# A change to a kernel

A Trainium2 kernel in Tile. Each change is traced through the code before it is run; then its result is given, and at the end why.

## The kernel

This version passes the check below. Parts that the changes do not touch are left out, as marked.

~~~python
from contextlib import ExitStack
import numpy as np
import concourse.bacc as bacc
import concourse.bass as bass
import concourse.tile as tile
from concourse import mybir
from concourse._compat import with_exitstack
from concourse.bass_utils import run_bass_kernel_spmd
from concourse.masks import make_causal_mask, make_identity
F32 = mybir.dt.float32
F16 = mybir.dt.float16
F32R = mybir.dt.float32r
BF16 = mybir.dt.bfloat16
FP8 = mybir.dt.float8e4
I32 = mybir.dt.int32
AF = mybir.ActivationFunctionType
ALU = mybir.AluOpType
AX = mybir.AxisListType
P = 128
C = 256
CK = C // P
BLK = 512
TT = BLK // P
D0 = 64
NH = 16
DK = 16
HG = 4
NG = NH // HG
# ... lines 29 to 57 stand in the diff
    tc: tile.TileContext,
    x_in: bass.AP,
    wqk0T: bass.AP,
    bqk0: bass.AP,
    wv0T: bass.AP,
    bv0: bass.AP,
    wo0T: bass.AP,
    bo0: bass.AP,
    wfT: bass.AP,
    bf: bass.AP,
    wqkv1T: bass.AP,
    wo1T: bass.AP,
    wrT: bass.AP,
    wkT: bass.AP,
    wvT: bass.AP,
    mu: bass.AP,
    cosd: bass.AP,
    sind: bass.AP,
    out: bass.AP,
):
    nc = tc.nc
    B, T, _ = x_in.shape
    NB = T // BLK
    PSUM = bass.MemoryType.PSUM
    const = ctx.enter_context(tc.tile_pool(name="const", bufs=1))
# ... lines 83 to 89 stand in the diff
    ident_b = const.tile([P, P], BF16, name="ident_b")
    make_identity(nc, ident_b)
    ident_h = const.tile([P, P], F16, name="ident_h")
    make_identity(nc, ident_h)
    mask_b = const.tile([P, P], BF16, name="mask_b")
    make_causal_mask(nc, mask_b, mask_val=NEG)
    maskT_b = const.tile([P, P], BF16, name="maskT_b")
    nc.gpsimd.memset(maskT_b, 0.0)
    nc.gpsimd.affine_select(
        out=maskT_b, in_=maskT_b, pattern=[[1, P]], compare_op=ALU.is_ge,
        fill=NEG, base=0, channel_multiplier=-1,
    )
    mhalf = const.tile([P, TT], F32, name="mhalf")
    nc.gpsimd.memset(mhalf, -0.5)
    def load_w(ap, name, cols):
        t = const.tile([P, CK, cols], F32, name=name)
        nc.sync.dma_start(t, ap.rearrange("(k p) n -> p k n", p=P))
        return t
    def load_row(ap, name, cols):
        t = const.tile([P, cols], F32, name=name)
        nc.sync.dma_start(t, ap.partition_broadcast(P))
        return t
    def load_x(b, qb):
        t = work.tile([P, TT, C], F32, tag="x", name=f"x_{b}_{qb}", bufs=3)
        nc.sync.dma_start(
            t, x_in[b, qb * BLK : (qb + 1) * BLK, :].rearrange("(t p) c -> p t c", p=P)
        )
        return t
    order = [(b, qb) for b in range(B) for qb in range(NB)]
    xs = {order[0]: load_x(*order[0])}
    wqk0 = load_w(wqk0T, "wqk0", 4 * D0)
    wv0 = load_w(wv0T, "wv0", D0)
# ... lines 122 to 133 stand in the diff
    wk = load_w(wkT, "wk", C)
    wv = load_w(wvT, "wv", C)
    mu_sb = const.tile([P, 2, CK], F32, name="mu_sb")
    nc.sync.dma_start(mu_sb, mu)
    omu_sb = const.tile([P, 2, CK], F32, name="omu_sb")
    nc.vector.tensor_scalar(omu_sb, mu_sb, -1.0, 1.0, ALU.mult, ALU.add)
    cos_sb = const.tile([P, T // P, DK // 2], F32, name="cos_sb")
    nc.sync.dma_start(cos_sb, cosd)
    sin_sb = const.tile([P, T // P, DK // 2], F32, name="sin_sb")
    nc.sync.dma_start(sin_sb, sind)
    nsin_sb = const.tile([P, T // P, DK // 2], F32, name="nsin_sb")
    nc.vector.tensor_scalar_mul(nsin_sb, sin_sb, -1.0)
    wf16 = const.tile([P, CK, C], F16, name="wf16")
    wcf, wce, wcm = (
        work.tile([P, CK * C], F32, tag="w2", name=f"wc{i}", bufs=W2) for i in range(3)
    )
    nc.sync.dma_start(
        wcf.rearrange("p (k n) -> p k n", k=CK), wfT.rearrange("(k p) n -> p k n", p=P)
    )
    nc.vector.tensor_scalar(wcf, wcf, 448.0, -448.0, ALU.min, ALU.max)
    nc.vector.tensor_scalar(
        wce.bitcast(I32), wcf.bitcast(I32), 0x7F800000, None, ALU.bitwise_and
    )
    nc.vector.tensor_scalar(wcm, wce, 2.0**-6, 1.5 * 2.0**20, ALU.max, ALU.mult)
    nc.vector.tensor_tensor(wcf, wcf, wcm, ALU.add)
    nc.vector.tensor_tensor(
        wf16.rearrange("p k n -> p (k n)"), wcf, wcm, ALU.subtract
    )
    pads = []
    for i in range(3):
        t = const.tile([P, TT, HG, SLOT], F32R, name=f"pad{i}")
        nc.gpsimd.memset(t.bitcast(F32), 0.0)
        pads.append(t)
    ones = const.tile([P, P], F32R, name="ones")
# ... lines 168 to 226 stand in the diff
                pt[:, t * P : (t + 1) * P],
                pad[:, t, :, :].rearrange("p h s -> p (h s)").bitcast(F32), ident,
            )
        sh = work.tile([P, BLK], F32R, tag="sh", name=name, bufs=3)
# ... lines 231 to 264 stand in the diff
        va = kv.tile([P, TT, D0 + 1], F32, tag="v0", name=f"v_{tag}", bufs=NB)
        nc.vector.tensor_tensor(
            va[:, :, :D0],
            pv[:, : TT * D0].rearrange("p (t d) -> p t d", t=TT),
            bv_bc[:, None, :].to_broadcast([P, TT, D0]),
            ALU.add,
# ... lines 271 to 343 stand in the diff
                rs = small.tile([P, 1], F32, tag="rs0", name=f"rs_{tag}_{t}")
                nc.vector.reciprocal(rs, o[:, C : C + 1])
# ... lines 346 to 547 stand in the diff
        nat = pt.rearrange("p (t h s) -> p t h s", t=TT, h=HG)
        rs = small.tile([P, TT, HG], F32, tag="rs1", name=f"rs_{tag}")
        nc.vector.reciprocal(rs, nat[:, :, :, DK])
        nc.vector.tensor_tensor(
            cn[:, :, g * HG * DK : (g + 1) * HG * DK].rearrange("p t (h d) -> p t h d", h=HG),
            nat[:, :, :, :DK],
# ... lines 554 to 676 stand in the diff
    )
    ang = np.outer(np.arange(T, dtype=np.float32), theta.astype(np.float32))
    lay = lambda a: np.ascontiguousarray(
        a.astype(np.float32).reshape(T // P, P, DK // 2).transpose(1, 0, 2)
    )
    return lay(np.cos(ang)), lay(np.sin(ang))
def kernel(**inputs):
    a = {n: np.asarray(v) for n, v in inputs.items()}
    x = a["L0_attn_y_all"]
    B, T, _ = x.shape
    cos, sin = _rope_tables(T)
    def T_(*names):
        return np.concatenate([a[n].T for n in names], axis=1)
    cols = lambda v: v.reshape(CK, P).T
    given = {
        "x": x,
        "wqk0T": T_("L0_attn_Wq", "L0_attn_Wq", "L0_attn_Wk", "L0_attn_Wk"),
        "bqk0": np.stack(
            [np.concatenate([a[n], a[n]]) for n in ("L0_attn_bq", "L0_attn_bk")], axis=1
# ... lines 696 to 699 left out
        "bo0": a["L0_attn_bo"],
        "wfT": T_("L0_ffn_weight"),
        "bf": a["L0_ffn_bias"],
        "wqkv1T": T_("L1_attn_W_Q", "L1_attn_W_K", "L1_attn_W_V"),
        "wo1T": T_("L1_attn_W_O"),
        "wrT": T_("L1_ffn_W_r"),
        "wkT": T_("L1_ffn_W_k"),
        "wvT": T_("L1_ffn_W_v"),
        "mu": np.stack([cols(a["L1_ffn_mu_r"]), cols(a["L1_ffn_mu_k"])], axis=1),
        "cosd": cos,
        "sind": sin,
    }
    nc = bacc.Bacc("TRN2", target_bir_lowering=False, num_devices=1)
    arrays, args = {}, []
    for name, v in given.items():
        v = np.ascontiguousarray(v)
        arrays[f"in_{name}"] = v
        args.append(
            nc.dram_tensor(
                f"in_{name}", v.shape, mybir.dt.from_np(v.dtype), kind="ExternalInput"
# ... lines 720 to 726 stand in the diff
~~~

## The check

Each version is built for the chip and then run in the instruction-level simulator with its race detector on. The run must end, and the outputs must be finite and agree with the reference within bounds. A version can fail by a data race, a semaphore race, a deadlock, NaN or inf, wrong values, a read of memory that it has not written, or a refusal by the build. The simulator fills memory that was never written with NaN and refuses most reads of bytes that still belong to an earlier tile. Tile gives a tile its slot at its first write; tiles of one tag take their slots in the order in which the code first writes them, while other ready work may be reordered; a deadlock over slots is found when the kernel is built.

## Change 1, to the kernel above

~~~diff
--- before.py
+++ after.py
@@ -29,29 +29,15 @@
 SLOT = 32
 LN_EPS = 1e-5
 NEG = -1e30
-W2, W4, PT = 8, 5, 4
-def weave(main, *sides):
-    gen, n = main
-    done = [0] * len(sides)
-    live = [True] * len(sides)
-    step = 0
-    for _ in gen:
-        step += 1
-        for i, (g, m, over) in enumerate(sides):
-            want = -(-m * step // max(over, 1))
-            while live[i] and done[i] < want:
-                try:
-                    next(g)
-                except StopIteration:
-                    live[i] = False
-                done[i] += 1
-    for i, (g, _, _) in enumerate(sides):
-        if live[i]:
-            for _ in g:
-                pass
-def chain(*gens):
-    for g in gens:
-        yield from g
+W2, W4, PT = 10, 4, 4
+def turns(*gens):
+    live = list(gens)
+    while live:
+        for g in list(live):
+            try:
+                yield next(g)
+            except StopIteration:
+                live.remove(g)
 @with_exitstack
 def seq_kernel(
     ctx: ExitStack,
@@ -83,7 +69,7 @@
     kv = ctx.enter_context(tc.tile_pool(name="kv", bufs=NB + 1))
     work = ctx.enter_context(tc.tile_pool(name="work", bufs=2))
     small = ctx.enter_context(tc.tile_pool(name="small", bufs=4))
-    ps = ctx.enter_context(tc.tile_pool(name="ps", bufs=3, space=PSUM))
+    ps = ctx.enter_context(tc.tile_pool(name="ps", bufs=6, space=PSUM))
     pav = ctx.enter_context(tc.tile_pool(name="pav", bufs=2, space=PSUM))
     ident = const.tile([P, P], F32, name="ident")
     make_identity(nc, ident)
@@ -122,12 +108,12 @@
     bqk = const.tile([P, 2], F32, name="bqk")
     nc.sync.dma_start(bqk, bqk0)
     bv_bc = load_row(bv0, "bv_bc", D0)
-    bo_bc = load_row(bo0, "bo_bc", C)
     bf_bc = load_row(bf, "bf_bc", C)
     wo0 = const.tile([D0 + 1, C + 1], F32, name="wo0")
     nc.gpsimd.memset(wo0, 0.0)
     nc.gpsimd.memset(wo0[D0 : D0 + 1, C : C + 1], 1.0)
     nc.sync.dma_start(wo0[:D0, :C], wo0T)
+    nc.sync.dma_start(wo0[D0 : D0 + 1, :C], bo0.rearrange("(o c) -> o c", o=1))
     wqkv1 = load_w(wqkv1T, "wqkv1", 3 * C)
     wo1 = load_w(wo1T, "wo1", C)
     wr = load_w(wrT, "wr", C)
@@ -168,59 +154,76 @@
     nc.gpsimd.memset(ones.bitcast(F32), 0.0)
     for h in range(HG):
         nc.gpsimd.memset(ones[h * SLOT : h * SLOT + 2, :].bitcast(F32), 1.0)
-    def sc_tile(name, dtype=F32):
-        return ps.tile([P, 2, BLK], dtype, tag="sc", name=name)
-    def bank(name):
+    parts = []
+    for src, name in ((ident_b, "ident_p"), (mask_b, "mask_p"), (maskT_b, "maskT_p")):
+        t = const.tile([P, HG, P], BF16, name=name)
+        for h in range(HG):
+            for v in range(HG):
+                nc.sync.dma_start(
+                    t[h * SLOT : (h + 1) * SLOT, v, :], src[v * SLOT : (v + 1) * SLOT, :]
+                )
+        parts.append(t)
+    ident_p, mask_p, maskT_p = parts
+    def bank(name, dtype=F32):
+        cols = BLK * (2 if dtype == F16 else 1)
+        return ps.tile([P, cols], dtype, tag="sc", name=name)
+    def avbank(name):
         return pav.tile([P, BLK], F32, tag="av", name=name)
-    def half(name, dtype=F32):
+    def w2(name, dtype=F32):
         return work.tile([P, BLK], dtype, tag="w2", name=name, bufs=W2)
-    def layernorm(x, dst, tag):
-        mv = small.tile([P, TT, 2], F32, tag="mv", name=f"mv_{tag}")
-        for t in range(TT):
-            st = small.tile([P, 6], F32, tag="st", name=f"st_{tag}_{t}")
-            nc.vector.bn_stats(st, x[:, t, :])
-            nc.vector.bn_aggr(mv[:, t, :], st)
-            if t == 1:
-                yield
-        v = small.tile([P, TT], F32, tag="v", name=f"v_{tag}")
-        nc.gpsimd.tensor_scalar(v, mv[:, :, 1], LN_EPS, None, ALU.add)
-        y = small.tile([P, TT], F32, tag="y", name=f"y_{tag}")
-        nc.gpsimd.tensor_tensor(y, v, mhalf, ALU.pow)
-        yield
-        for t in range(TT):
-            nc.vector.tensor_scalar(
-                dst[:, t, :], x[:, t, :], mv[:, t, 0:1], y[:, t : t + 1],
-                ALU.subtract, ALU.mult, saturate=False,
-            )
-            if t == 1:
-                yield
-        yield
-    def transposed(src, dst, tag):
-        pt = sc_tile(f"pt_{tag}")
-        for k in range(CK):
-            for t in range(TT):
-                nc.tensor.transpose(
-                    pt[:, k, t * P : (t + 1) * P], src[:, t, k * P : (k + 1) * P], ident
-                )
-        nc.vector.tensor_copy(dst[:, 0, :], pt[:, 0, :])
-        nc.scalar.copy(dst[:, 1, :], pt[:, 1, :])
-        yield
-    def w4(name, dtype=F32):
-        return work.tile([P, CK * BLK], dtype, tag="w4", name=name, bufs=W4)
+    def w2n(name):
+        return w2(name).rearrange("p (t c) -> p t c", t=2)
+    def w4(name, more=0):
+        return work.tile([P, CK * (BLK + more)], F32, tag="w4", name=name, bufs=W4)
     def w4n(name):
         return w4(name).rearrange("p (t c) -> p t c", t=TT)
     def w4t(name):
         return w4(name).rearrange("p (k n) -> p k n", k=CK)
+    HALF = BLK // 2
+    def stats(x, hf, tag):
+        mv = small.tile([P, 2, 2], F32, tag="mv", name=f"mv_{tag}_{hf}")
+        for j in range(2):
+            st = small.tile([P, 6], F32, tag="st", name=f"st_{tag}_{hf}_{j}")
+            nc.vector.bn_stats(st, x[:, 2 * hf + j, :])
+            nc.vector.bn_aggr(mv[:, j, :], st)
+        v = small.tile([P, 2], F32, tag="v", name=f"v_{tag}_{hf}")
+        nc.gpsimd.tensor_scalar(v, mv[:, :, 1], LN_EPS, None, ALU.add)
+        y = small.tile([P, 2], F32, tag="y", name=f"y_{tag}_{hf}")
+        nc.gpsimd.tensor_tensor(y, v, mhalf[:, :2], ALU.pow)
+        return mv, y
+    def normalize(x, hf, my, dst):
+        mv, y = my
+        for j in range(2):
+            nc.vector.tensor_scalar(
+                dst[:, j, :], x[:, 2 * hf + j, :], mv[:, j, 0:1], y[:, j : j + 1],
+                ALU.subtract, ALU.mult, saturate=False,
+            )
+    def transpose(src, dst, name, copy):
+        pt = bank(f"pt_{name}")
+        for k in range(CK):
+            for j in range(2):
+                at = k * HALF + j * P
+                nc.tensor.transpose(pt[:, at : at + P], src[:, j, k * P : (k + 1) * P], ident)
+        copy(dst, pt.rearrange("p (k n) -> p k n", k=CK))
     def token_mm(dst, lhsT, w, t):
         for k in range(CK):
             nc.tensor.matmul(
                 dst, lhsT[:, k, t * P : (t + 1) * P], w[:, k, :],
                 start=(k == 0), stop=(k == CK - 1),
             )
-    def shift_rows(nm, pad, heads, name):
+    def normal_T(x, dst, hf, tag, copy):
+        my = stats(x, hf, tag)
+        yield 0.5
+        xn = w2n(f"xn_{tag}_{hf}")
+        normalize(x, hf, my, xn)
+        yield 0.5
+        transpose(xn, dst[:, :, hf * HALF : (hf + 1) * HALF], f"{tag}_{hf}", copy)
+        yield 0.6
+    def shift_pads(nm, pad, heads):
         hi, lo = pad[:, :, :heads, 0], pad[:, :, :heads, 1]
         nc.vector.tensor_copy(hi, nm)
         nc.vector.tensor_tensor(lo, nm, hi.bitcast(F32), ALU.subtract)
+    def shift_rows(pad, name):
         pt = bank(f"pt_{name}")
         for t in range(TT):
             nc.tensor.transpose(
@@ -231,34 +234,31 @@
         nc.scalar.copy(sh, pt)
         return sh
     kT0, v0 = {}, {}
-    def l0_attention(b, qb, x):
+    def layer0(b, qb, x):
         tag = f"a0_{b}_{qb}"
-        xn = w4n(f"xn_{tag}")
-        yield from layernorm(x, xn, tag)
-        for t in range(TT):
-            nc.gpsimd.tensor_tensor(x[:, t, :], x[:, t, :], bo_bc, ALU.add)
         xT = w4t(f"xT_{tag}")
-        yield from transposed(xn, xT, tag)
-        pq = sc_tile(f"pq_{tag}")
+        yield from turns(
+            normal_T(x, xT, 0, tag, nc.scalar.copy),
+            normal_T(x, xT, 1, tag, nc.vector.tensor_copy),
+        )
+        kT = kv.tile([P, BLK], F32R, tag="kT0", name=f"kT_{tag}", bufs=NB)
+        qh = w2(f"qh_{tag}", F32R)
+        ql = w2(f"ql_{tag}", F32R)
         for i in range(2):
+            pq = bank(f"pq_{tag}_{i}")
             for k in range(CK):
                 nc.tensor.matmul(
-                    pq[:, i, :], wqk0[:, k, i * P : (i + 1) * P], xT[:, k, :],
+                    pq, wqk0[:, k, i * P : (i + 1) * P], xT[:, k, :],
                     start=(k == 0), stop=(k == CK - 1),
                 )
-        qh = half(f"qh_{tag}", F32R)
-        nc.scalar.activation(qh, pq[:, 0, :], AF.Identity, bias=bqk[:, 0:1])
-        ql = half(f"ql_{tag}", F32R)
-        nc.vector.scalar_tensor_tensor(
-            ql, pq[:, 0, :], bqk[:, 0:1], qh.bitcast(F32), ALU.add, ALU.subtract
-        )
-        kT = kv.tile([P, BLK], F32R, tag="kT0", name=f"kT_{tag}", bufs=NB)
-        nc.scalar.activation(kT, pq[:, 1, :], AF.Identity, bias=bqk[:, 1:2])
-        nc.vector.scalar_tensor_tensor(
-            kT[D0:, :], pq[D0:, 1, :], bqk[D0:, 1:2], kT[D0:, :].bitcast(F32),
-            ALU.add, ALU.subtract,
-        )
-        yield
+            hi = (qh, kT)[i]
+            lo, r = ((ql, slice(0, P)), (kT, slice(D0, P)))[i]
+            nc.scalar.activation(hi, pq, AF.Identity, bias=bqk[:, i : i + 1])
+            nc.vector.scalar_tensor_tensor(
+                lo[r, :], pq[r, :], bqk[r, i : i + 1], hi[r, :].bitcast(F32),
+                ALU.add, ALU.subtract,
+            )
+            yield 1.8
         pv = bank(f"pv_{tag}")
         for t in range(TT):
             token_mm(pv[:, t * D0 : (t + 1) * D0], xT, wv0, t)
@@ -271,73 +271,64 @@
         )
         nc.gpsimd.memset(va[:, :, D0 : D0 + 1], 1.0)
         kT0[qb], v0[qb] = kT, va
-        yield
+        yield 1.8
         mx = small.tile([P, TT, NB], F32, tag="mx0", name=f"mx_{tag}")
         for t in range(TT):
-            for kb0 in range(0, qb + 1, 2):
-                sc = sc_tile(f"m_{tag}_{t}_{kb0}")
-                for kb in range(kb0, min(kb0 + 2, qb + 1)):
-                    w = BLK if kb < qb else (t + 1) * P
-                    for q in (qh, ql):
-                        nc.tensor.matmul(
-                            sc[:, kb - kb0, :w], q[:, t * P : (t + 1) * P], kT0[kb][:, :w],
-                            start=(q is qh), stop=(kb < qb and q is ql),
-                        )
-                    if kb == qb:
-                        nc.tensor.matmul(
-                            sc[:, kb - kb0, w - P : w], ident_b, mask_b,
-                            start=False, stop=True,
-                        )
-                    nc.vector.reduce_max(mx[:, t, kb : kb + 1], sc[:, kb - kb0, :w], axis=AX.X)
-                yield
+            for kb in range(qb + 1):
+                sc = bank(f"m_{tag}_{t}_{kb}")
+                w = BLK if kb < qb else (t + 1) * P
+                for q in (qh, ql):
+                    nc.tensor.matmul(
+                        sc[:, :w], q[:, t * P : (t + 1) * P], kT0[kb][:, :w],
+                        start=(q is qh), stop=(kb < qb and q is ql),
+                    )
+                if kb == qb:
+                    nc.tensor.matmul(sc[:, w - P : w], ident_b, mask_b, start=False, stop=True)
+                nc.vector.reduce_max(mx[:, t, kb : kb + 1], sc[:, :w], axis=AX.X)
+                if kb % 2 or kb == qb:
+                    yield 0.6 * (1 + kb % 2)
         nm = small.tile([P, TT], F32, tag="nm0", name=f"nm_{tag}")
         nc.vector.tensor_reduce(nm, mx[:, :, : qb + 1], AX.X, ALU.max, negate=True)
-        sh = shift_rows(nm[:, :, None], pads[2], 1, f"sh_{tag}")
-        yield
-        av = bank(f"av_{tag}")
+        shift_pads(nm[:, :, None], pads[2], 1)
+        yield 0.3
+        sh = shift_rows(pads[2], f"sh_{tag}")
+        yield 0.5
+        av = avbank(f"av_{tag}")
         nkt = (qb + 1) * TT
-        def weights(kts):
-            sc = sc_tile(f"s_{tag}_{kts[0]}")
-            pT = work.tile([P, 2, BLK], F32, tag="pT", name=f"p_{tag}_{kts[0]}", bufs=PT)
-            c0s = [max(kt - qb * TT, 0) * P for kt in kts]
-            for j, (kt, c0) in enumerate(zip(kts, c0s)):
+        last = None
+        for kt in range(nkt + 1):
+            now = None
+            if kt < nkt:
+                sc = bank(f"s_{tag}_{kt}")
+                pT = w2(f"p_{tag}_{kt}")
+                c0 = max(kt - qb * TT, 0) * P
                 keys = kT0[kt // TT][:, (kt % TT) * P : (kt % TT + 1) * P]
-                nc.tensor.matmul(sc[:, j, c0:], keys, qh[:, c0:], start=True, stop=False)
-                nc.tensor.matmul(sc[:, j, c0:], keys, ql[:, c0:], start=False, stop=False)
-                last = kt < qb * TT
-                nc.tensor.matmul(sc[:, j, c0:], ones, sh[:, c0:], start=False, stop=last)
-                if not last:
+                nc.tensor.matmul(sc[:, c0:], keys, qh[:, c0:], start=True, stop=False)
+                nc.tensor.matmul(sc[:, c0:], keys, ql[:, c0:], start=False, stop=False)
+                diag = kt >= qb * TT
+                nc.tensor.matmul(sc[:, c0:], ones, sh[:, c0:], start=False, stop=not diag)
+                if diag:
                     nc.tensor.matmul(
-                        sc[:, j, c0 : c0 + P], ident_b, maskT_b, start=False, stop=True
+                        sc[:, c0 : c0 + P], ident_b, maskT_b, start=False, stop=True
                     )
-            if kts[0] < qb * TT:
-                nc.scalar.activation(pT, sc, AF.Exp, scale=D0**-0.5)
-            else:
-                for j, c0 in enumerate(c0s):
-                    nc.scalar.activation(pT[:, j, c0:], sc[:, j, c0:], AF.Exp, scale=D0**-0.5)
-            return pT, c0s
-        def weighted(kts, pT, c0s):
-            for j, (kt, c0) in enumerate(zip(kts, c0s)):
+                nc.scalar.activation(pT[:, c0:], sc[:, c0:], AF.Exp, scale=D0**-0.5)
+                now = (kt, pT, c0)
+            if last is not None:
+                k, p, c = last
                 nc.tensor.matmul(
-                    av[: D0 + 1, c0:], v0[kt // TT][:, kt % TT, :], pT[:, j, c0:],
-                    start=(kt == 0), stop=(kt == nkt - 1),
-                )
-        last = None
-        for kt in range(0, nkt, 2):
-            kts = (kt, kt + 1)
-            now = (kts, *weights(kts))
-            if last is not None:
-                weighted(*last)
+                    av[: D0 + 1, c:], v0[k // TT][:, k % TT, :], p[:, c:],
+                    start=(k == 0), stop=(k == nkt - 1),
+                )
             last = now
-            yield
-        weighted(*last)
-        cx = half(f"cx_{tag}")[: D0 + 1, :]
+            yield 1.6
+        cx = w2(f"cx_{tag}")[: D0 + 1, :]
         nc.scalar.copy(cx, av[: D0 + 1, :])
-        yield
-        for t0 in range(0, TT, 2):
-            po = sc_tile(f"po_{tag}_{t0}")
-            for t in (t0, t0 + 1):
-                o = po[:, t - t0, :]
+        yield 0.4
+        qhT = work.tile([P, CK, BLK], F16, tag="w2", name=f"qhT_{tag}", bufs=W2)
+        def rest(hf):
+            t2 = slice(2 * hf, 2 * hf + 2)
+            for t in range(2 * hf, 2 * hf + 2):
+                o = bank(f"po_{tag}_{t}")
                 nc.tensor.matmul(
                     o[:, : C + 1], cx[:, t * P : (t + 1) * P], wo0, start=True, stop=True
                 )
@@ -346,202 +337,215 @@
                 nc.vector.scalar_tensor_tensor(
                     x[:, t, :], o[:, :C], rs, x[:, t, :], ALU.mult, ALU.add
                 )
-            yield
-    def l0_ffn(b, qb, x):
-        tag = f"f0_{b}_{qb}"
-        q8 = work.tile([P, TT, C], FP8, tag="q8", name=f"q8_{tag}", bufs=1)
-        yield from layernorm(x, q8, tag)
-        qh = work.tile([P, TT, C], F16, tag="w2", name=f"qh_{tag}", bufs=W2)
-        nc.gpsimd.tensor_copy(qh, q8)
-        for t in range(TT):
-            nc.gpsimd.tensor_tensor(x[:, t, :], x[:, t, :], bf_bc, ALU.add)
-        yield
-        pt = sc_tile(f"pt_{tag}", F16)
-        for k in range(CK):
-            for t in range(TT):
-                nc.tensor.transpose(
-                    pt[:, k, t * P : (t + 1) * P], qh[:, t, k * P : (k + 1) * P], ident_h
-                )
-        qhT = work.tile([P, CK, BLK], F16, tag="w2", name=f"qhT_{tag}", bufs=W2)
-        nc.vector.tensor_copy(qhT, pt)
-        yield
-        po = sc_tile(f"po_{tag}")
-        for t in range(TT):
-            token_mm(po[:, t // 2, (t % 2) * C : (t % 2 + 1) * C], qhT, wf16, t)
-        oh = work.tile([P, TT * C], F16, tag="w2", name=f"oh_{tag}", bufs=W2)
-        nc.scalar.copy(oh, po.rearrange("p a n -> p (a n)"))
-        nc.gpsimd.tensor_tensor(
-            x.rearrange("p t c -> p (t c)"), x.rearrange("p t c -> p (t c)"), oh, ALU.add
-        )
-        yield
+            my = stats(x, hf, f"f{tag}")
+            yield 1.0
+            q8 = work.tile([P, 2, C], FP8, tag="q8", name=f"q8_{tag}_{hf}", bufs=2)
+            normalize(x, hf, my, q8)
+            q16 = work.tile([P, 2, C], F16, tag="h16", name=f"q16_{tag}_{hf}", bufs=3)
+            nc.gpsimd.tensor_copy(q16, q8)
+            nc.gpsimd.tensor_tensor(
+                x[:, t2, :], x[:, t2, :], bf_bc[:, None, :].to_broadcast([P, 2, C]), ALU.add
+            )
+            yield 0.5
+            pt = bank(f"ptf_{tag}_{hf}", F16)
+            for k in range(CK):
+                for j in range(2):
+                    at = k * HALF + j * P
+                    nc.tensor.transpose(
+                        pt[:, at : at + P], q16[:, j, k * P : (k + 1) * P], ident_h
+                    )
+            nc.vector.tensor_copy(
+                qhT[:, :, hf * HALF : (hf + 1) * HALF],
+                pt[:, :BLK].rearrange("p (k n) -> p k n", k=CK),
+            )
+            yield 0.5
+            po = bank(f"pof_{tag}_{hf}")
+            for j in range(2):
+                token_mm(po[:, j * C : (j + 1) * C], qhT, wf16, 2 * hf + j)
+            oh = work.tile([P, 2 * C], F16, tag="h16", name=f"oh_{tag}_{hf}", bufs=3)
+            nc.scalar.copy(oh, po)
+            xf = x[:, t2, :].rearrange("p t c -> p (t c)")
+            nc.gpsimd.tensor_tensor(xf, xf, oh, ALU.add)
+            yield 0.6
+        yield from turns(rest(0), rest(1))
     kT1, v1, q1 = {}, {}, {}
     VW = NH * (DK + 1) + SLOT - DK - 1
-    def l1_project(b, qb, x):
+    def project1(b, qb, x):
         tag = f"a1_{b}_{qb}"
-        xn = w4n(f"xn_{tag}")
-        yield from layernorm(x, xn, tag)
         xT = w4t(f"xT_{tag}")
-        yield from transposed(xn, xT, tag)
-        kT = kv.tile([P, NG, BLK], F32R, tag="kT1", name=f"kT_{tag}")
+        yield from turns(
+            normal_T(x, xT, 0, tag, nc.scalar.copy),
+            normal_T(x, xT, 1, tag, nc.vector.tensor_copy),
+        )
         va = kv.tile([P, TT, VW], F32, tag="v1", name=f"v_{tag}")
         nc.gpsimd.memset(va, 1.0)
-        kT1[b, qb], v1[b, qb] = kT, va
-        qs = [
-            [
-                work.tile([P, 2, BLK], F32R, tag="qT1", name=f"q{n}_{tag}_{g}", bufs=6)
-                for n in "hl"
-            ]
-            for g in range(0, NG, 2)
-        ]
-        q1[b, qb] = qs
+        v1[b, qb] = va
         H2 = DK // 2
-        for t in range(TT):
+        roped = {}
+        def project(t):
             it = qb * TT + t
-            cols = slice(t * P, (t + 1) * P)
-            pq = sc_tile(f"pq_{tag}_{t}")
-            token_mm(pq[:, 0, :], xT, wqkv1[:, :, : 2 * C], t)
-            token_mm(pq[:, 1, :C], xT, wqkv1[:, :, 2 * C :], t)
-            qk = half(f"qk_{tag}_{t}")
-            nc.scalar.copy(qk, pq[:, 0, :])
+            pq = bank(f"pq_{tag}_{t}")
+            token_mm(pq, xT, wqkv1[:, :, : 2 * C], t)
+            pv = bank(f"pv_{tag}_{t}")
+            token_mm(pv[:, :C], xT, wqkv1[:, :, 2 * C :], t)
+            qk = w2(f"qk_{tag}_{t}")
+            nc.scalar.copy(qk, pq)
             nc.scalar.copy(
                 va[:, t, : NH * (DK + 1)].rearrange("p (h d) -> p h d", h=NH)[:, :, :DK],
-                pq[:, 1, :C].rearrange("p (h d) -> p h d", h=NH),
-            )
-            yield
-            ra = half(f"ra_{tag}_{t}")
-            nc.gpsimd.tensor_tensor(
-                ra.rearrange("p (h d) -> p h d", d=H2), qk.rearrange("p (h d) -> p h d", d=H2),
-                cos_sb[:, it : it + 1, :].to_broadcast([P, 4 * NH, H2]), ALU.mult,
+                pv[:, :C].rearrange("p (h d) -> p h d", h=NH),
             )
             qk2 = qk.rearrange("p (h z d) -> p h z d", z=2, d=H2)
-            rb = half(f"rb_{tag}_{t}")
+            rb = w2(f"rb_{tag}_{t}")
             rb2 = rb.rearrange("p (h z d) -> p h z d", z=2, d=H2)
             for z, s in ((0, nsin_sb), (1, sin_sb)):
                 nc.gpsimd.tensor_tensor(
                     rb2[:, :, z, :], qk2[:, :, 1 - z, :],
                     s[:, it : it + 1, :].to_broadcast([P, 2 * NH, H2]), ALU.mult,
                 )
-            qd = half(f"qd_{tag}_{t}")
+            qk3 = qk.rearrange("p (h d) -> p h d", d=H2)
+            nc.gpsimd.tensor_tensor(
+                qk3, qk3, cos_sb[:, it : it + 1, :].to_broadcast([P, 4 * NH, H2]), ALU.mult
+            )
+            nc.gpsimd.tensor_tensor(qk[:, C:], qk[:, C:], rb[:, C:], ALU.add)
+            qd = w2(f"qd_{tag}_{t}")
             nc.gpsimd.tensor_tensor(
                 qd.rearrange("p (h z d) -> p h z d", z=2, d=DK),
                 *(
                     r[:, :C].rearrange("p (h d) -> p h d", d=DK)[:, :, None, :]
                     .to_broadcast([P, NH, 2, DK])
-                    for r in (ra, rb)
+                    for r in (qk, rb)
                 ),
                 ALU.add,
             )
-            nc.gpsimd.tensor_tensor(ra[:, C:], ra[:, C:], rb[:, C:], ALU.add)
-            kn = half(f"kn_{tag}_{t}", F32R)
+            roped[t] = qk, qd
+        def halves(t):
+            qk, qd = roped[t]
+            kn = w2(f"kn_{tag}_{t}", F32R)
             kn2 = kn.rearrange("p (h z d) -> p h z d", z=2, d=DK)
-            rk = ra[:, C:].rearrange("p (h d) -> p h d", d=DK)
+            rk = qk[:, C:].rearrange("p (h d) -> p h d", d=DK)
             nc.scalar.copy(kn2[:, :, 0, :], rk)
             nc.vector.tensor_tensor(
                 kn2[:, :, 1, :], rk, kn2[:, :, 0, :].bitcast(F32), ALU.subtract
             )
-            yield
+            roped[t] = kn, qd
+        def slots(t):
+            kn, qd = roped.pop(t)
+            cols = slice(t * P, (t + 1) * P)
+            if t == 0:
+                kT1[b, qb] = kv.tile([P, NG, BLK], F32R, tag="kT1", name=f"kT_{tag}")
+                q1[b, qb] = [
+                    [
+                        work.tile([P, 2, BLK], F32R, tag="qT1", name=f"q{n}_{tag}_{g}", bufs=6)
+                        for n in "hl"
+                    ]
+                    for g in range(0, NG, 2)
+                ]
             pk = bank(f"pk_{tag}_{t}")
             for g in range(NG):
                 nc.tensor.transpose(
                     pk[:, g * P : (g + 1) * P], kn[:, g * P : (g + 1) * P].bitcast(F32), ident
                 )
-            nc.scalar.copy(kT[:, :, cols], pk.rearrange("p (g n) -> p g n", g=NG))
+            nc.scalar.copy(kT1[b, qb][:, :, cols], pk.rearrange("p (g n) -> p g n", g=NG))
             pt = bank(f"pt_{tag}_{t}")
             for g in range(NG):
                 nc.tensor.transpose(
                     pt[:, g * P : (g + 1) * P], qd[:, g * P : (g + 1) * P], ident
                 )
-            for g, (qh, ql) in enumerate(qs):
+            for g, (qh, ql) in enumerate(q1[b, qb]):
                 src = pt[:, 2 * g * P : 2 * (g + 1) * P].rearrange("p (g n) -> p g n", g=2)
                 nc.scalar.copy(qh[:, :, cols], src)
                 nc.vector.tensor_tensor(
                     ql[:, :, cols], src, qh[:, :, cols].bitcast(F32), ALU.subtract
                 )
-            yield
-    shifts = {}
-    def l1_maxima(b, qb, g):
-        tag = f"m1_{b}_{qb}_{g}"
+        project(0)
+        yield 2.8
+        project(1)
+        yield 2.8
+        halves(0)
+        project(2)
+        yield 2.8
+        while not q_free(b, qb):
+            yield 0.0
+        slots(0)
+        yield 1.0
+        halves(1)
+        project(3)
+        yield 2.8
+        slots(1)
+        yield 1.0
+        halves(2)
+        yield 0.3
+        slots(2)
+        yield 1.0
+        halves(3)
+        yield 0.3
+        slots(3)
+        yield 1.0
+    def maxima(b, qb, g, s, mx):
+        t, kb = divmod(s, qb + 1)
         qh, ql = (q[:, g % 2, :] for q in q1[b, qb][g // 2])
-        mx = small.tile([P, TT, HG, NB], F32, tag="mx1", name=f"mx_{tag}")
-        for t in range(TT):
-            cols = slice(t * P, (t + 1) * P)
-            for kb in range(qb + 1):
-                w = BLK if kb < qb else (t + 1) * P
-                scs = [sc_tile(f"m_{tag}_{t}_{kb}_{i}") for i in range(2)]
-                for q in (qh, ql):
-                    for h in range(HG):
-                        r = slice(h * SLOT, (h + 1) * SLOT)
-                        nc.tensor.matmul(
-                            scs[h // 2][:, h % 2, :w], q[r, cols], kT1[b, kb][r, g, :w],
-                            start=(q is qh), stop=(kb < qb and q is ql),
-                        )
-                if kb == qb:
-                    for h in range(HG):
-                        nc.tensor.matmul(
-                            scs[h // 2][:, h % 2, w - P : w], ident_b, mask_b,
-                            start=False, stop=True,
-                        )
-                for i in range(2):
-                    nc.vector.reduce_max(
-                        mx[:, t, 2 * i : 2 * i + 2, kb], scs[i][:, :, :w], axis=AX.X
-                    )
-                yield
-        nm = small.tile([P, TT, HG], F32, tag="nm1", name=f"nm_{tag}")
-        nc.vector.tensor_reduce(nm, mx[:, :, :, : qb + 1], AX.X, ALU.max, negate=True)
-        shifts[b, qb, g] = shift_rows(nm, pads[g % 2], HG, f"sh_{tag}")
-        yield
-    def l1_context(b, qb, g, cn):
-        tag = f"c1_{b}_{qb}_{g}"
-        qh, ql = (q[:, g % 2, :] for q in q1[b, qb][g // 2])
-        sh = shifts.pop((b, qb, g))
-        nkt = (qb + 1) * TT
-        av = bank(f"av_{tag}")
-        def weights(kt):
-            c0 = max(kt - qb * TT, 0) * P
-            kcols = slice((kt % TT) * P, (kt % TT + 1) * P)
-            scs = [sc_tile(f"s_{tag}_{kt}_{i}") for i in range(2)]
-            for i in range(3):
+        cols = slice(t * P, (t + 1) * P)
+        w = BLK if kb < qb else (t + 1) * P
+        scs = [bank(f"m_{b}_{qb}_{g}_{s}_{h}") for h in range(HG)]
+        for q in (qh, ql):
+            for h in range(HG):
+                r = slice(h * SLOT, (h + 1) * SLOT)
+                nc.tensor.matmul(
+                    scs[h][:, :w], q[r, cols], kT1[b, kb][r, g, :w],
+                    start=(q is qh), stop=(kb < qb and q is ql),
+                )
+        if kb == qb:
+            for v in range(HG):
                 for h in range(HG):
                     r = slice(h * SLOT, (h + 1) * SLOT)
                     nc.tensor.matmul(
-                        scs[h // 2][:, h % 2, c0:],
-                        ones[r, :] if i == 2 else kT1[b, kt // TT][r, g, kcols],
-                        sh[r, c0:] if i == 2 else (qh, ql)[i][r, c0:],
-                        start=(i == 0), stop=(i == 2 and kt < qb * TT),
+                        scs[h][:, w - P + v * SLOT : w], ident_p[r, v, :],
+                        mask_p[r, v, v * SLOT :], start=False, stop=(v == HG - 1),
                     )
-            if kt >= qb * TT:
+        for h in range(HG):
+            nc.vector.reduce_max(mx[:, t, h, kb : kb + 1], scs[h][:, :w], axis=AX.X)
+    def scores(b, qb, g, kt, sh):
+        qh, ql = (q[:, g % 2, :] for q in q1[b, qb][g // 2])
+        c0 = max(kt - qb * TT, 0) * P
+        kcols = slice((kt % TT) * P, (kt % TT + 1) * P)
+        diag = kt >= qb * TT
+        scs = [bank(f"s_{b}_{qb}_{g}_{kt}_{h}") for h in range(HG)]
+        for i in range(3):
+            for h in range(HG):
+                r = slice(h * SLOT, (h + 1) * SLOT)
+                nc.tensor.matmul(
+                    scs[h][:, c0:],
+                    ones[r, :] if i == 2 else kT1[b, kt // TT][r, g, kcols],
+                    sh[r, c0:] if i == 2 else (qh, ql)[i][r, c0:],
+                    start=(i == 0), stop=(i == 2 and not diag),
+                )
+        if diag:
+            for v in range(HG):
                 for h in range(HG):
+                    r = slice(h * SLOT, (h + 1) * SLOT)
                     nc.tensor.matmul(
-                        scs[h // 2][:, h % 2, c0 : c0 + P], ident_b, maskT_b,
-                        start=False, stop=True,
+                        scs[h][:, c0 : c0 + (v + 1) * SLOT], ident_p[r, v, :],
+                        maskT_p[r, v, : (v + 1) * SLOT], start=False, stop=(v == HG - 1),
                     )
-            pTs = []
-            for i in range(2):
-                pT = work.tile(
-                    [P, 2, BLK], F32, tag="pT", name=f"p_{tag}_{kt}_{i}", bufs=PT
-                )
-                nc.scalar.activation(pT[:, :, c0:], scs[i][:, :, c0:], AF.Exp, scale=DK**-0.5)
-                pTs.append(pT)
-            return pTs, c0
-        def weighted(kt, pTs, c0):
-            for h in range(HG):
-                at = (g * HG + h) * (DK + 1)
-                nc.tensor.matmul(
-                    av[h * SLOT : (h + 1) * SLOT, c0:],
-                    v1[b, kt // TT][:, kt % TT, at : at + SLOT],
-                    pTs[h // 2][:, h % 2, c0:],
-                    start=(kt == 0), stop=(kt == nkt - 1),
-                )
-        last = None
-        for kt in range(nkt):
-            now = (kt, *weights(kt))
-            if last is not None:
-                weighted(*last)
-            last = now
-            yield
-        weighted(*last)
-        cs = half(f"cs_{tag}")
-        nc.scalar.copy(cs, av)
+        pTs = [
+            work.tile([P, 2, BLK], F32, tag="pT", name=f"p_{b}_{qb}_{g}_{kt}_{i}", bufs=PT)
+            for i in range(2)
+        ]
+        for h in range(HG):
+            nc.scalar.activation(
+                pTs[h // 2][:, h % 2, c0:], scs[h][:, c0:], AF.Exp, scale=DK**-0.5
+            )
+        return pTs, c0
+    def weighted(b, qb, g, kt, av, pTs, c0):
+        for h in range(HG):
+            at = (g * HG + h) * (DK + 1)
+            nc.tensor.matmul(
+                av[h * SLOT : (h + 1) * SLOT, c0:],
+                v1[b, kt // TT][:, kt % TT, at : at + SLOT],
+                pTs[h // 2][:, h % 2, c0:],
+                start=(kt == 0), stop=(kt == (qb + 1) * TT - 1),
+            )
+    def to_tokens(g, cs, cn, tag):
         pt = bank(f"pt_{tag}")
         for t in range(TT):
             nc.tensor.transpose(pt[:, t * P : (t + 1) * P], cs[:, t * P : (t + 1) * P], ident)
@@ -554,123 +558,206 @@
             rs[:, :, :, None].to_broadcast([P, TT, HG, DK]),
             ALU.mult,
         )
-        yield
-    def l1_output(b, qb, x, cn):
-        tag = f"o1_{b}_{qb}"
+    before = {}
+    def layer1_end(b, qb, x, cn):
+        tag = f"f1_{b}_{qb}"
+        xf = x.rearrange("p t c -> p (t c)")
         cT = w4t(f"cT_{tag}")
-        yield from transposed(cn, cT, tag)
-        po = sc_tile(f"po_{tag}")
-        for t in range(TT):
-            token_mm(po[:, t // 2, (t % 2) * C : (t % 2 + 1) * C], cT, wo1, t)
-        nc.vector.tensor_tensor(
-            x.rearrange("p t c -> p (t c)"), po.rearrange("p a n -> p (a n)"),
-            x.rearrange("p t c -> p (t c)"), ALU.add,
-        )
-        yield
-    before = {}
-    def l1_ffn(b, qb, x):
-        tag = f"f1_{b}_{qb}"
-        xn = w4n(f"xn_{tag}")
-        yield from layernorm(x, xn, tag)
-        xs_ = work.tile([P, CK, BLK + 1], F32, tag="xs", name=f"xs_{tag}", bufs=1)
+        xs_ = w4(f"xs_{tag}", 1).rearrange("p (k n) -> p k n", k=CK)
+        cur = xs_[:, :, 1:]
         if qb == 0:
             nc.gpsimd.memset(xs_[:, :, 0:1], 0.0)
         else:
             nc.gpsimd.tensor_copy(xs_[:, :, 0:1], before[0])
-        cur = xs_[:, :, 1:]
-        yield from transposed(xn, cur, tag)
+        def attended(hf):
+            cols = slice(hf * HALF, (hf + 1) * HALF)
+            copy = (nc.scalar.copy, nc.vector.tensor_copy)[hf]
+            transpose(cn[:, 2 * hf : 2 * hf + 2, :], cT[:, :, cols], f"c{tag}_{hf}", copy)
+            yield 0.6
+            po = bank(f"po_{tag}_{hf}")
+            for j in range(2):
+                token_mm(po[:, j * C : (j + 1) * C], cT, wo1, 2 * hf + j)
+            h2 = slice(hf * 2 * C, (hf + 1) * 2 * C)
+            nc.vector.tensor_tensor(xf[:, h2], po, xf[:, h2], ALU.add)
+            yield 1.8
+            yield from normal_T(x, cur, hf, tag, (nc.scalar.copy, nc.vector.tensor_copy)[hf])
+        yield from turns(attended(0), attended(1))
         before[0] = small.tile([P, CK, 1], F32, tag="before", name=f"before_{tag}", bufs=2)
         nc.gpsimd.tensor_copy(before[0], xs_[:, :, BLK : BLK + 1])
-        mixed = []
-        for i in range(2):
+        def mixed(i):
             m = w4t(f"mix_{tag}_{i}")
             for k in range(CK):
-                tm = half(f"tm_{tag}_{i}_{k}")
                 nc.scalar.activation(
-                    tm, xs_[:, k, :BLK], AF.Copy, scale=omu_sb[:, i, k : k + 1]
+                    m[:, k, :], xs_[:, k, :BLK], AF.Copy, scale=omu_sb[:, i, k : k + 1]
                 )
                 nc.vector.scalar_tensor_tensor(
-                    m[:, k, :], cur[:, k, :], mu_sb[:, i, k : k + 1], tm, ALU.mult, ALU.add
-                )
-            mixed.append(m)
-            yield
-        xr, xk = mixed
-        pk = sc_tile(f"pk_{tag}")
+                    m[:, k, :], cur[:, k, :], mu_sb[:, i, k : k + 1], m[:, k, :],
+                    ALU.mult, ALU.add,
+                )
+            return m
+        xk = mixed(1)
+        yield 0.4
+        xr = mixed(0)
+        yield 0.4
+        ka = w4t(f"ka_{tag}")
         for d in range(CK):
+            pk = bank(f"pk_{tag}_{d}")
             for k in range(CK):
                 nc.tensor.matmul(
-                    pk[:, d, :], wk[:, k, d * P : (d + 1) * P], xk[:, k, :],
+                    pk, wk[:, k, d * P : (d + 1) * P], xk[:, k, :],
                     start=(k == 0), stop=(k == CK - 1),
                 )
-        ka = w4t(f"ka_{tag}")
-        nc.scalar.activation(ka, pk, AF.Relu)
-        nc.gpsimd.tensor_tensor(ka, ka, ka, ALU.mult)
-        yield
-        pr = sc_tile(f"pr_{tag}")
+            nc.scalar.activation(ka[:, d, :], pk, AF.Relu)
+            nc.gpsimd.tensor_tensor(ka[:, d, :], ka[:, d, :], ka[:, d, :], ALU.mult)
+            yield 1.8
+        sg = w4(f"sg_{tag}")
+        prs = [bank(f"pr_{tag}_{hf}") for hf in range(2)]
         for t in range(TT):
-            token_mm(pr[:, t // 2, (t % 2) * C : (t % 2 + 1) * C], xr, wr, t)
-        sg = w4n(f"sg_{tag}").rearrange("p t c -> p (t c)")
-        nc.scalar.activation(sg, pr.rearrange("p a n -> p (a n)"), AF.Sigmoid)
-        yield
-        po = sc_tile(f"po_{tag}")
-        for t in range(TT):
-            token_mm(po[:, t // 2, (t % 2) * C : (t % 2 + 1) * C], ka, wv, t)
-        nc.vector.tensor_tensor(sg, po.rearrange("p a n -> p (a n)"), sg, ALU.mult)
-        xf = x.rearrange("p t c -> p (t c)")
-        nc.gpsimd.tensor_tensor(xf, xf, sg, ALU.add)
-        nc.sync.dma_start(
-            out[b, qb * BLK : (qb + 1) * BLK, :].rearrange("(t p) c -> p t c", p=P), x
-        )
-        yield
-    def before_scores(i):
+            token_mm(prs[t // 2][:, (t % 2) * C : (t % 2 + 1) * C], xr, wr, t)
+        for hf in range(2):
+            nc.scalar.activation(sg[:, hf * BLK : (hf + 1) * BLK], prs[hf], AF.Sigmoid)
+        yield 3.6
+        for hf in range(2):
+            h2 = slice(hf * BLK, (hf + 1) * BLK)
+            po = bank(f"pw_{tag}_{hf}")
+            for j in range(2):
+                token_mm(po[:, j * C : (j + 1) * C], ka, wv, 2 * hf + j)
+            nc.vector.tensor_tensor(sg[:, h2], po, sg[:, h2], ALU.mult)
+            nc.gpsimd.tensor_tensor(xf[:, h2], xf[:, h2], sg[:, h2], ALU.add)
+            t0 = qb * BLK + hf * HALF
+            nc.sync.dma_start(
+                out[b, t0 : t0 + HALF, :].rearrange("(t p) c -> p t c", p=P),
+                x[:, 2 * hf : 2 * hf + 2, :],
+            )
+            yield 1.8
+    N = len(order)
+    at = [(0, 0), NG]
+    def q_free(b, qb):
+        return at[0] == (b, qb) or at[1] > 1
+    def first_part(i):
         b, qb = order[i]
         if i > 0:
             xs[b, qb] = load_x(b, qb)
         x = xs[b, qb]
-        return chain(l0_attention(b, qb, x), l0_ffn(b, qb, x), l1_project(b, qb, x)), (
-            30 + TT * (qb // 2 + 1) + 2 * (qb + 1)
-        )
-    def n_maxima(i):
-        return TT * (order[i][1] + 1) + 1
-    def n_context(i):
-        return TT * (order[i][1] + 1) + 1
-    N = len(order)
-    for _ in before_scores(0)[0]:
+        yield from layer0(b, qb, x)
+        yield from project1(b, qb, x)
+    groups = [(i, b, qb, g) for i, (b, qb) in enumerate(order) for g in range(NG)]
+    steps = [TT * (qb + 1) for _, b, qb, g in groups]
+    shifts = {}
+    def all_maxima():
+        for G, (i, b, qb, g) in enumerate(groups):
+            n = steps[G]
+            lead = steps[max(G - 1, 0)]
+            for s in range(n):
+                yield G - 1 + (s + 1) / n - 2 / lead, i
+                if s == 0:
+                    mx = small.tile([P, TT, HG, NB], F32, tag="mx1", name=f"mx_{b}_{qb}_{g}")
+                maxima(b, qb, g, s, mx)
+            nm = small.tile([P, TT, HG], F32, tag="nm1", name=f"nm_{b}_{qb}_{g}")
+            nc.vector.tensor_reduce(nm, mx[:, :, :, : qb + 1], AX.X, ALU.max, negate=True)
+            shift_pads(nm, pads[G % 2], HG)
+            shifts[G] = None
+    def shift_of(G):
+        i, b, qb, g = groups[G]
+        shifts[G] = shift_rows(pads[G % 2], f"sh_{b}_{qb}_{g}")
+    for _ in first_part(0):
         pass
-    for _ in l1_maxima(*order[0], 0):
+    mq = all_maxima()
+    due, need = next(mq)
+    def run_maxima(position):
+        nonlocal due, need
+        while due is not None and due <= position + 1e-6:
+            while need > done_first:
+                finish_first()
+            due, need = next(mq, (None, None))
+    done_first = 0
+    first = end = None
+    credit = 0.0
+    def finish_first():
+        nonlocal first, done_first
+        for _ in first:
+            pass
+        first = None
+        done_first += 1
+    def beside(floor):
+        nonlocal first, end, credit, done_first
+        while credit > floor:
+            if first is not None:
+                c = next(first, None)
+                if c == 0.0:
+                    return
+                if c is None:
+                    first = None
+                    done_first += 1
+                    continue
+            elif end is not None:
+                c = next(end, None)
+                if c is None:
+                    end = None
+                    continue
+            else:
+                credit = 0.0
+                return
+            credit -= c
+    run_maxima(-1 + (steps[0] - 1) / steps[0] )
+    shift_of(0)
+    last = None
+    tail = None
+    cns = {}
+    for G, (i, b, qb, g) in enumerate(groups):
+        n = steps[G]
+        at[:] = (b, qb), g
+        if g == 0:
+            cns[i] = w4n(f"cn_{b}_{qb}")
+            if i + 1 < N:
+                first = first_part(i + 1)
+                n_first = 3 * n - 1
+                w_first = 36 + 9 * ((qb + 1) % NB + 1)
+                w_end, n_end = 19, n - 2
+            else:
+                n_first = w_first = 0
+                w_end, n_end = 19, 4 * n - 2
+        av = avbank(f"av_{b}_{qb}_{g}")
+        for kt in range(n):
+            if i > 0 and (g, kt) == (NG - 1 if i + 1 < N else 0, 2):
+                end = layer1_end(*order[i - 1], xs[order[i - 1]], cns.pop(i - 1))
+            rate = w_first / n_first if first is not None else w_end / n_end
+            credit += rate
+            now = (b, qb, g, kt, av, *scores(b, qb, g, kt, shifts[G]))
+            if rate > 3:
+                beside(rate * 2 / 3)
+            if tail is not None:
+                to_tokens(*tail)
+                tail = None
+            if last is not None:
+                weighted(*last)
+                if last[2] != g:
+                    lg = last[2]
+                    cs = w2(f"cs_{G - 1}")
+                    nc.scalar.copy(cs, last[4])
+                    lcn = cns[i] if g > 0 else cns[i - 1]
+                    tail = (lg, cs, lcn, f"c_{G - 1}")
+            last = now
+            if rate > 1.8:
+                beside(rate / 3)
+            if kt == n - 1 and G + 1 < len(groups):
+                shift_of(G + 1)
+            run_maxima(G + kt / n)
+            beside(0.0)
+        if g == NG - 1 and end is not None:
+            for _ in end:
+                pass
+            end = None
+    weighted(*last)
+    cs = w2("cs_last")
+    nc.scalar.copy(cs, last[4])
+    to_tokens(NG - 1, cs, cns[N - 1], "c_last")
+    if end is not None:
+        for _ in end:
+            pass
+    b, qb = order[N - 1]
+    for _ in layer1_end(b, qb, xs[b, qb], cns.pop(N - 1)):
         pass
-    ending = None
-    for i, (b, qb) in enumerate(order):
-        x = xs[b, qb]
-        cn = w4n(f"cn_{b}_{qb}")
-        total = NG * n_context(i)
-        if i + 1 < N:
-            coming, n_coming = before_scores(i + 1)
-        for g in range(NG):
-            sides = []
-            if g + 1 < NG:
-                sides.append((l1_maxima(b, qb, g + 1), n_maxima(i), n_context(i)))
-                if i + 1 < N:
-                    sides.append((take(coming, n_coming // 3 + 1), n_coming // 3 + 1, n_context(i)))
-                if ending is not None:
-                    sides.append((take(ending, 6), 6, n_context(i)))
-            elif i + 1 < N:
-                for _ in coming:
-                    pass
-                sides.append((l1_maxima(*order[i + 1], 0), n_maxima(i + 1), n_context(i)))
-            weave((l1_context(b, qb, g, cn), n_context(i)), *sides)
-        if ending is not None:
-            for _ in ending:
-                pass
-        ending = chain(l1_output(b, qb, x, cn), l1_ffn(b, qb, x))
-    for _ in ending:
-        pass
-def take(gen, n):
-    for _ in range(n):
-        try:
-            yield next(gen)
-        except StopIteration:
-            return
 def _rope_tables(T):
     theta = np.float32(1.0) / np.float32(10000.0) ** (
         np.arange(0, DK, 2, dtype=np.float32) / np.float32(DK)
@@ -720,7 +807,7 @@
             ).ap()
         )
     args.append(nc.dram_tensor("out_y", (B, T, C), F32, kind="ExternalOutput").ap())
-    with tile.TileContext(nc) as tc:
+    with tile.TileContext(nc, linearize=True) as tc:
         seq_kernel(tc, *args)
     r = run_bass_kernel_spmd(nc, [arrays], core_ids=[0])
     return r.results[0]["out_y"]
~~~

### Trace

1. Hunks in order.
- `W2, W4, PT = 10, 4, 4`; `weave`/`chain` go, `turns` (round robin) comes.
- `ps` has 6 one-bank slots, where three tiles of `[P, 2, BLK]` took two banks each; `pav` keeps 2.
- `bo_bc` goes; `bo0` is loaded by DMA into row `D0` of `wo0`.
- `ident_p`, `mask_p`, `maskT_p` are built with SBUF-to-SBUF DMAs. Layernorm, transposes and layer 0 work in halves; the p tiles of layer 0 move from `pT` to `w2`, and tag `h16` is new.
- `project1` is staged, with `slots` held by `q_free`; the layer 1 masks use 32-row pieces.
- `layer1_end` merges output and FFN, with `xs_` in tag `w4`. The driver is rewritten with `credit`, `beside`, `run_maxima`.
- `linearize=True`.

2. `wo0`. Writers in order: memset 0 over all, memset 1 at `[D0, C]`, DMA of `[:D0, :C]`, DMA of `[D0:D0+1, :C]`. All regions are written before use. Row `D0` of `cx` is the sum s, because column `D0` of `va` is 1. Then `o[:, :C]` = ctx·Wo + s·bo, and times `rs` = 1/s it gives ctx·Wo/s + bo. This equals the removed addition.

3. Masks. `t[h*32:(h+1)*32, v, :]` receives `src[v*32:(v+1)*32, :]`. In `maxima`, piece v sums ident[32v+k, m]·mask[32v+k, n], so output rows 32v..32v+31 get their mask row and the others get 0. For v=1 the columns start at 32; smaller keys are visible to those queries, so nothing is lost. For v=3 the width is 32, and `mask_p[r, 3, 96:]` is 32 wide. In `scores`, keys 32v.. mask only queries n < key, hence columns below (v+1)·32. The products are finite. Does a bank see two row tiles? Bank `scs[h]` gets only rows `r` of head h, masks included, so the row-tile warning on the Trainium skill's page PSUM — Partial Sum Buffer is met.

4. Start bits. Each head has its own bank, and one `start` per bank comes from the first matmul, over `[:, :w]` or `[:, c0:]`. Every later piece lies inside those columns, so it adds. No second group opens in the bank.

5. Banks: 6 + 2 = 8. The largest live set is four in `maxima` or `scores`. Are any held across a yield? In `transpose`, `rest`, `slots` and `project` the evacuating copy is emitted before the yield; `prs` are two at once. In `pav`, av(G-1) is last read at kt=0 of G and av(G) is first written by `weighted` at kt=1, so layer 1 holds one and layer 0 one. Two suffice.

6. Could `w4` with 4 slots deadlock? At g=3, kt≥2 of block i: cn(i-1), cn(i), then `xs_`, then `cT` make four. `beside` advances `end` only when `first is not None` is false, so xT of `project1` has been consumed. After `attended`, cn(i-1) and cT are free: cn(i), `xs_`, xk, xr. `ka` follows after `xs_` has its last read in `mixed(0)`; `sg` follows after xk is read. The peak is exactly 4. In the last block `end` starts at g=0, kt=2, and cn(N-1) is first written at g=1, kt=1: still four, or fewer. During `first`: cn(i-1), cn(i) and one xT.

7. `w2` with 10. At the stall before `slots(0)`: kn0, qd0, qk1, qd1, qk2, qd2, six, plus `cs` makes seven. `project(2)` momentarily has kn0, qd0, qk1, qd1, qk2, rb, qd2: seven, eight with `cs`. Layer 0: qh, ql and two or three p tiles; later cx and `qhT`. `h16`: q16_0, q16_1 and then oh_0 make three; by oh_0 the transposes of q16_0 are emitted. `pT`: the previous kt's two plus two new is 4.

8. Does `finish_first` spin for ever on `yield 0.0`? It needs `q_free` false, that is g<2. The first due of the next block is 3 + 1/n' − 2/lead relative to the block; lead ≥ 4 gives at least 2.5, so g is at least 2 and `at[1] > 1` holds. For `first_part(0)`, `at[0] == (0, 0)`. In `beside`, `c == 0.0` returns. It closes there.

9. `qT1` with 6: at g=2 the pair of g 0 and 1 has been read by all of their scores and maxima. Two old plus four new is six.

10. Are the shifts ready? For G+1 the last due is G + 1 − 2/n, reached at kt = n−2; the resumed generator runs the last `maxima` and then `shift_pads` before its next yield. `shift_of(G+1)` runs at kt = n−1. Initially, position −0.25 passes due −0.5. Pads alternate, and `pads[2]` belongs to layer 0 alone.

11. `x` with 3: x(i+1) is loaded at block i, after x(i-2)'s `end` was drained at g=3 of block i−1. `kT1` and `v1` have NB+1: the oldest batch's readers are already emitted when the second block of the next batch writes.

12. Rope in place: both `rb2` products read `qk` before `qk3` is multiplied by cos, then `qk[:, C:]` adds `rb`. `qd` reads `[:, :C]` of the cosine product and `rb`. Tile orders GpSimd's own dependences. The order of operations is right.

13. Tails. `cs` is copied at kt=0 of G, `to_tokens` runs at kt=1; `lcn` is `cns[i - 1]` at g=0, and the pop in the last block is at kt=2, later. `before[0]` is read before its replacement is created. Every half of cT, xT and `cur` is written before a whole read: `mixed` follows both `turns`.

14. Space: w2 +4096, w4 −3968, xs −4128, h16 +3072, parts +3072, bo_bc −1024; net about 1 KiB. T and therefore NB are not printed, so the total cannot be fixed. For NB=4: const about 33.2 KB, work 100.5 KB, kv 76.4 KB, small 2.6 KB, together about 212.7 thousand bytes against about 212,800. That would be tight but inside; fewer blocks leave room.

15. Names: `pt_a1_…_0` occurs in `transpose` and again in `slots`. The tag is explicit and the tiles are separate objects; whether the builder objects to a repeated name is not printed. Of `linearize=True` the Trainium skill does not say anything; under program order the slot counts above hold.

16. Operands: GpSimd touches only SBUF; `bank(..., F16)` is 2048 bytes and its transposes fill aligned contiguous runs; `qhT` halves are written before `token_mm` reads tokens 2hf and 2hf+1.

17. Weighing: no certain fault was found. The riskiest access is the fourth `w4` tile beside cn(i-1) and cn(i), closed by `if first is not None:` in `beside`, which keeps `end` behind `first`. The remaining exposures are space (H) and an uncounted slot (D). The forecast is a pass.

Verdict before the run: it passes the check (chance of passing: 81 in 100).

### Result

The version passed the check. It also gave the right result on a Trainium2 chip.

## Why change 1 passed

A near version deadlocked:

~~~text
DeadlockException: Deadlock detected!
Tile qh_a1_1_0_2_10318 (needed by I-10333, InstTensorCopy from kernel.py::456) is waiting for a slot of tag 'qT1' of pool 'work' (bufs=6); all of that tag's slots are held by qh_a1_0_3_0_6947, qh_a1_0_3_2_6949, qh_a1_1_0_0_10316, ql_a1_0_3_0_6948, ql_a1_0_3_2_6950, ql_a1_1_0_0_10317.
If the tiles on a line above must be live at the same time, raise bufs= for their tag or give some of them another tag.
  line 803, in kernel: with tile.TileContext(nc, linearize=True) as tc:
~~~

From that version to this one:

~~~diff
--- before.py
+++ after.py
@@ -465,4 +465,6 @@
         project(2)
         yield 2.8
+        while not q_free(b, qb):
+            yield 0.0
         slots(0)
         yield 1.0
@@ -630,4 +632,7 @@
             yield 1.8
     N = len(order)
+    at = [(0, 0), NG]
+    def q_free(b, qb):
+        return at[0] == (b, qb) or at[1] > 1
     def first_part(i):
         b, qb = order[i]
@@ -680,4 +685,6 @@
             if first is not None:
                 c = next(first, None)
+                if c == 0.0:
+                    return
                 if c is None:
                     first = None
@@ -700,5 +707,5 @@
     for G, (i, b, qb, g) in enumerate(groups):
         n = steps[G]
-        x = xs[b, qb]
+        at[:] = (b, qb), g
         if g == 0:
             cns[i] = w4n(f"cn_{b}_{qb}")
@@ -706,5 +713,5 @@
                 first = first_part(i + 1)
                 n_first = 3 * n - 1
-                w_first = 48 + 11 * ((qb + 1) % NB + 1)
+                w_first = 36 + 9 * ((qb + 1) % NB + 1)
                 w_end, n_end = 19, n - 2
             else:
~~~

The easiest break was tag `qT1` with `bufs=6`. A block owns four such tiles: `qh` and `ql` for pair 0 (groups 0 and 1) and for pair 2 (groups 2 and 3). `slots(0)` of the next block first writes four more while the current block is still scored. That fits only once pair 0 of the current block has had its last reader: 2 + 4 = 6.

`while not q_free(b, qb):` with `at[1] > 1` holds `slots(0)` until the main loop has reached group 2, after the scores and maxima of groups 0 and 1. `if c == 0.0: return` lets `beside` hand back control, and `at[:] = (b, qb), g` advances the condition.

The near version lacks these lines. It also has the larger `w_first`, `48 + 11 * ...` against `36 + 9 * ...`, which advances `first` faster; the run does not separate the two differences, but only the guard fixes the earliest group for `slots(0)`. Its message lists the four tiles of `a1_0_3` and the first two of `a1_1_0`, while `qh_a1_1_0_2` waits. Likely the remaining readers of the old pair 0 stood later in the order fixed by `linearize=True`. The six slots and their holders come from code and message, not from a skill page. `finish_first` cannot spin: the next block's first maxima fall due after position 2.5, where `g` is already 2.

The trace in hindsight. Steps 8 and 9 decided it: `at[1] > 1` holds when `finish_first` runs, and "Two old plus four new is six". Step 9 leaves the guard unquoted, though steps 1 and 7 place the stall before `slots(0)`. Step 17 ranks `w4` as riskiest; its count of four recounts correctly, but the near run broke on `qT1`.

Step 14's assumption NB=4 agrees with the message, where `a1_1_0` follows `a1_0_3`; its sum recounts to 212,704 padded bytes, only about 100 under the limit of about 212,800. The result settles that space, the repeated name of step 15, and `linearize=True`, all left open because the printed code did not decide them.

To carry over. When one block's tiles are written ahead while the previous block is still read, count old and new tiles against `bufs` at the first write, in emission order. Then check that a stalling generator both returns control and has its condition advanced, including where it is drained by a plain loop.
